# A change to a kernel

A Trainium2 kernel in Tile for eight cores. Each change is traced through the code before it is run; then its result is given, and at the end why.

## The inputs

From the reference program:

~~~python
kernel_name = 'mk_seq_preln_d1_jaxref_r8_dd3721'
_drawn_inputs = setup_float32
def setup_float32(seed: int=0):
    np.random.seed(seed)
    _w = jnp.asarray
    def _L0_attn_setup():
        import jax, jax.numpy as jnp
        import numpy as np
        B, L, D_IN, D_OUT, H, WIN = (1, 256, 128, 128, 16, 64)
        D_H = D_OUT // H
        key = jax.random.key(0)
        ks = jax.random.split(key, 5)
        s = 0.02
        return {'x': jax.random.normal(ks[0], (B, L, D_IN), dtype=jnp.float32), 'Wq': jax.random.normal(ks[1], (D_IN, D_OUT), dtype=jnp.float32) * s, 'Wk': jax.random.normal(ks[2], (D_IN, D_OUT), dtype=jnp.float32) * s, 'Wv': jax.random.normal(ks[3], (D_IN, D_OUT), dtype=jnp.float32) * s, 'Wo': jax.random.normal(ks[4], (D_OUT, D_IN), dtype=jnp.float32) * s}
    _L0_attn_in = _L0_attn_setup()
    def _L0_ffn_setup():
        import jax, jax.numpy as jnp
        import numpy as np
        TOP_K = 2
        CAPACITY_FACTOR = 1.0
        key = jax.random.key(0)
        ks = jax.random.split(key, 4)
        sl, bs, hs, ffn, E = (256, 8, 128, 512, 8)
        x = jax.random.normal(ks[0], (sl, bs, hs), dtype=jnp.float32)
        w_router = jax.random.normal(ks[1], (hs, E), dtype=jnp.float32) * 0.02
        w1 = jax.random.normal(ks[2], (E, hs, ffn), dtype=jnp.float32) * 0.02
        w2 = jax.random.normal(ks[3], (E, ffn, hs), dtype=jnp.float32) * 0.02
        bias = jnp.zeros((1, 1, hs), dtype=jnp.float32)
        return {'x': x, 'w_router': w_router, 'w1': w1, 'w2': w2, 'bias': bias}
    _L0_ffn_in = _L0_ffn_setup()
    _d = {'L0_attn_x': _L0_attn_in['x'], 'L0_attn_Wq': _L0_attn_in['Wq'], 'L0_attn_Wk': _L0_attn_in['Wk'], 'L0_attn_Wv': _L0_attn_in['Wv'], 'L0_attn_Wo': _L0_attn_in['Wo'], 'L0_ffn_w_router': _L0_ffn_in['w_router'], 'L0_ffn_w1': _L0_ffn_in['w1'], 'L0_ffn_w2': _L0_ffn_in['w2'], 'L0_ffn_bias': _L0_ffn_in['bias']}
    _x0 = _d['L0_attn_x']
    _d['L0_attn_x'] = jax.random.normal(jax.random.fold_in(jax.random.key(0), 1), (8, 1024, 128), dtype=_x0.dtype)
    del _x0
    return _d
def setup_float32(seed=0):
    import zlib
    import numpy as np
    out = dict(_drawn_inputs(seed))
    spreads = {'L0_ffn_bias': (0.0, 0.1)}
    factors = {'L0_attn_Wq': 8.0,
     'L0_attn_Wk': 8.0,
     'L0_attn_Wv': 8.0,
     'L0_attn_Wo': 7.971,
     'L0_ffn_w_router': 5.303,
     'L0_ffn_w1': 4.756,
     'L0_ffn_w2': 4.689}
    for name, (base, spread) in spreads.items():
        noise = np.random.default_rng([zlib.crc32(name.encode()), seed]).standard_normal(out[name].shape)
        drawn = base * np.exp(spread * noise) if base else spread * noise
        out[name] = jnp.asarray(drawn.astype(out[name].dtype))
    for name, factor in factors.items():
        out[name] = (out[name] * factor).astype(out[name].dtype)
    return out
def setup_inputs():
    return {k: jnp.asarray(v).astype(jnp.bfloat16) for k, v in setup_float32(0).items()}
~~~

## The kernel

This version passes the check below. Parts that the changes do not touch are left out, as marked.

~~~python
import ml_dtypes
import numpy as np
import concourse.bass as bass
from concourse import mybir
F32 = mybir.dt.float32
BF16 = mybir.dt.bfloat16
F16 = mybir.dt.float16
ALU = mybir.AluOpType
AF = mybir.ActivationFunctionType
AX = mybir.AxisListType
CORES = ("core_a", "core_b", "hbm")
SSCALE = 2.0**-16
def input_shard_spec():
    return {"L0_attn_x": (CORES, None, None)}
def _consts():
    p = np.arange(128)
    s = p // 32
    i = p % 32
    ident = np.eye(128)
    selT = (i[:, None] == i[None, :]).astype(np.float32)
    c = np.arange(96)
    age = c[None, :] - i[:, None]
    tri = np.where((age >= 0) & (age < 64), 0.0, -30000.0)
    tri4 = np.tile(tri, (1, 4))
# ... lines 25 to 28 left out
    iota = np.tile((1000 + np.arange(128))[None, :], (128, 1))
    lstrict = (p[:, None] < p[None, :]).astype(np.float32)
    cb = np.concatenate([lstrict, iota], 1).astype(np.float16)
    tb = np.tile(-1e-6 * np.arange(8), (128, 2))
# ... lines 33 to 39 left out
def kernel(tc, ins, outs):
# ... lines 41 to 44 left out
    Q = range(4)
    ET = mybir.EngineType
    with (
        tc.tile_pool(name="w", bufs=1) as wp,
        tc.tile_pool(name="act", bufs=1) as ap,
        tc.tile_pool(name="tmp", bufs=2) as tp,
        tc.tile_pool(name="psb", bufs=2, space=bass.MemoryType.PSUM) as pb,
        tc.tile_pool(name="psa", bufs=2, space=bass.MemoryType.PSUM) as pa,
        tc.tile_pool(name="pss", bufs=2, space=bass.MemoryType.PSUM) as pss,
    ):
        big = lambda: pb.tile([128, 2, 512], F32, name="big")
        accb = lambda: pa.tile([128, 512], F32, name="accb")
        sm = lambda: pss.tile([128, 512], F32, name="sm")
        sm16 = lambda: pss.tile([128, 1024], F16, name="sm16", tag="sm")
        xv = x[0].rearrange("(q p c) d -> p q c d", q=4, c=2)
        xsa = ap.tile([128, 4, 2, 128], BF16, name="xs")
        xs = [xsa[:, q] for q in Q]
        ca = wp.tile([128, 816], F16, name="ca")
        cf = wp.tile([128, 16], F32, name="cf")
        cb = wp.tile([128, 256], F16, name="cb")
        sones = wp.tile([128, 32], BF16, name="sones")
        wqkv = [wp.tile([128, 128], BF16, name=f"wqkv{k}") for k in range(4)]
        wr = wp.tile([128, 8], BF16, name="wr")
        bias = wp.tile([128, 128], BF16, name="bias")
        lt = wp.tile([128, 64], F32, name="lt")
        w1 = wp.tile([128, 8, 512], BF16, name="w1")
        w2 = wp.tile([128, 8, 4, 128], BF16, name="w2")
# ... lines 72 to 75 left out
        nc.sync.dma_start(out=wqkv[1][:], in_=ins["L0_attn_Wk"][:, :])
        nc.scalar.preload_act_table_set("natural_log_exp_and_others")
        nc.sync.dma_start(out=wqkv[2][:], in_=ins["L0_attn_Wv"][:, :])
        nc.sync.dma_start(out=ca[:, 128:816], in_=ca_d[:, 128:816])
# ... lines 80 to 99 left out
        ones = wp.tile([128, 128], F16, name="ones")
        mhalf = wp.tile([128, 2], F32, name="mhalf")
        nc.gpsimd.memset(mhalf[:], -0.5)
        eps = wp.tile([128, 1], F32, name="eps")
        nc.vector.memset(eps[:], 1e-5)
        nc.vector.memset(ones[:], 1.0)
        def bn(src):
            st = tp.tile([128, 2, 6], F32, name="st", bufs=4)
            mv = tp.tile([128, 2, 2], F32, name="mv", bufs=8)
            for c in range(2):
                nc.vector.bn_stats(out=st[:, c], in_=src[:, c])
            for c in range(2):
                nc.vector.bn_aggr(out=mv[:, c], in_=st[:, c])
            return mv
        def rstd_act(mv):
            r = tp.tile([128, 2], F32, name="rstd", bufs=8)
            nc.scalar.activation(r[:], mv[:, :, 1], AF.Ln, bias=eps[:])
            nc.scalar.activation(r[:], r[:], AF.Exp, scale=-0.5)
            return r
        def rstd_pool(mv):
            r = tp.tile([128, 2], F32, name="rstd", bufs=8)
            nc.gpsimd.tensor_scalar(out=r[:], in0=mv[:, :, 1], scalar1=1e-5, scalar2=None, op0=ALU.add)
            nc.gpsimd.tensor_tensor(out=r[:], in0=r[:], in1=mhalf[:], op=ALU.pow)
            return r
        def normalize(src, dst, mv, r):
            for c in range(2):
                nc.vector.tensor_scalar(
                    out=dst[:, c], in0=src[:, c], scalar1=mv[:, c, 0:1], scalar2=r[:, c : c + 1],
                    op0=ALU.subtract, op1=ALU.mult,
                )
        qT = [ap.tile([128, 320], F16, name=f"qT{q}") for q in Q]
        kx = [ap.tile([128, 8, 4, 32], F16, name=f"kx{q}") for q in Q]
        vx = [ap.tile([128, 8, 4, 4, 8], F16, name=f"vx{q}") for q in Q]
        kT = [ap.tile([128, 256], F16, name=f"kT{q}") for q in Q]
        vc = [ap.tile([128, 8, 4, 8], F16, name=f"vc{q}") for q in Q]
        xnT = [ap.tile([128, 256], F16, name=f"xnT{q}") for q in Q]
        nc.gpsimd.memset(qT[3][:, 256:320], 0.0)
        S = {}
        zr = wp.tile([128, 512], F16, name="zr")
        nc.vector.memset(zr[:], 0.0)
        def h_bn(q):
            S["mv", q] = bn(xs[q])
        def h_rs(q):
            S["r", q] = rstd_act(S["mv", q])
        def h_norm(q):
            xn = tp.tile([128, 2, 128], F16, name="xn", bufs=3)
            normalize(xs[q], xn, S["mv", q], S["r", q])
            S["xn", q] = xn
        def h_T(q):
            ps = sm16()
            for c in range(2):
                nc.tensor.transpose(ps[:, c * 128 : (c + 1) * 128], S["xn", q][:, c], ident)
            S["hps", q] = ps
        def h_xt(q):
            nc.vector.tensor_copy(
                out=xnT[q][:].rearrange("p (t c) -> p c t", c=2),
                in_=S["hps", q][:, 0:256].rearrange("p (c t) -> p c t", c=2),
            )
        def h_qk(q):
            ps = sm()
            S["qk", q] = ps
            nc.tensor.matmul(ps[:, 0:256], wqkv[0][:], xnT[q][:], start=True, stop=True)
            nc.tensor.matmul(ps[:, 256:512], wqkv[1][:], xnT[q][:], start=True, stop=True)
        def h_cp(q):
            ps = S["qk", q]
            nc.scalar.copy(kT[q][:], ps[:, 256:512])
            nc.scalar.copy(qT[q][:, 0:256], ps[:, 0:256])
            if q:
                nc.gpsimd.tensor_copy(out=qT[q - 1][:, 256:320], in_=qT[q][:, 0:64])
        def h_kx(q, lo=0, n=8):
            sh = [128, n, 4, 32]
            nc.vector.tensor_tensor(
                out=kx[q][:, lo : lo + n],
                in0=kT[q][:].rearrange("p (b i) -> p b i", i=32)[:, lo : lo + n].unsqueeze(2).broadcast_to(sh),
                in1=hm.unsqueeze(1).broadcast_to(sh), op=ALU.mult,
            )
        def h_v(q):
            ps = sm()
            for b in range(8):
                for s in range(4):
                    nc.tensor.matmul(
                        ps[32 * s : 32 * s + 32, 32 * b : 32 * b + 32], xnT[q][:, 32 * b : 32 * b + 32],
                        wqkv[2][:].rearrange("p (g s d) -> p g s d", g=4, s=4)[:, :, s], start=True, stop=True,
                    )
            S["v", q] = ps
        def h_vc(q, dve=False):
            ps = S["v", q]
            if dve:
                nc.vector.tensor_copy(out=vc[q][:].rearrange("p b g d -> p (b g d)"), in_=ps[:, 0:256])
            else:
                nc.scalar.copy(vc[q][:].rearrange("p b g d -> p (b g d)"), ps[:, 0:256])
        def h_vx(q):
            sh = [128, 32, 4, 8]
            nc.vector.tensor_tensor(
                out=vx[q][:].rearrange("p b g s d -> p (b g) s d"),
                in0=vc[q][:].rearrange("p b g d -> p (b g) d").unsqueeze(2).broadcast_to(sh),
                in1=vm.unsqueeze(1).broadcast_to(sh), op=ALU.mult,
            )
# ... lines 198 to 200 left out
        quads = [slice(32 * g, 32 * g + 32) for g in range(4)]
        def sc(G, gp):
            q, u = divmod(G, 2)
            ps = big()
            S["sc", G, gp] = ps
            for gg in range(2):
                r = quads[2 * gp + gg]
                nc.tensor.matmul(
                    ps[:, gg, 0:384].rearrange("p (j k c) -> p j k c", j=4, k=3)[:, :, 0:3:2],
                    selT[r], tri2[r], start=True, stop=False, skip_group_check=True,
                )
            for j in range(4):
                b = 4 * u + j
                for gg in range(2):
                    r = quads[2 * gp + gg]
                    nc.tensor.matmul(
                        ps[:, gg, j * 96 : (j + 1) * 96], kx[q][r, b].rearrange("p s i -> p (s i)"),
                        qT[q][r, b * 32 : b * 32 + 96], start=False, stop=True, skip_group_check=True,
                    )
        def ex_(G, gp):
            P = tp.tile([128, 2, 384], BF16, name="P", bufs=6)
            nc.scalar.activation(P[:], S["sc", G, gp][:, :, 0:384], AF.Exp, scale=8.0**-0.5)
            S["P", G, gp] = P
        def pv(G):
            q, u = divmod(G, 2)
            Ps = [S["P", G, 0], S["P", G, 1]]
            if u == 1 and q < 3:
                acc[q + 1] = accb()
            for j in range(4):
                b = 4 * u + j
                gb = 8 * q + b
                for qq in (q, q + 1):
                    lo, hi = max(32 * gb, 256 * qq), min(32 * gb + 96, 256 * qq + 256)
                    if lo >= hi or qq > 3:
                        continue
                    for k in range(2):
                        for g in range(4):
                            lhsT = vx[q][:, b, g].rearrange("p s d -> p (s d)") if k == 0 else sones[:]
                            oo = k * 256 - 256 * qq
                            nc.tensor.matmul(
                                acc[qq][quads[g], lo + oo : hi + oo], lhsT,
                                Ps[g // 2][:, g % 2, j * 96 + lo - 32 * gb : j * 96 + hi - 32 * gb],
                                start=(first[qq] < 4), stop=False, skip_group_check=True,
                            )
                            first[qq] += 1
        def warm(q, n):
            for k in range(n):
                nc.tensor.matmul(
                    acc[q][:], zr[:, 0:128], zr[:], start=(first[q] == 0), stop=False, skip_group_check=True
                )
        x2a = ap.tile([128, 4, 2, 128], F32, name="x2")
        xfa = ap.tile([128, 4, 2, 128], F16, name="xf")
        qva = ap.tile([128, 64, 2], F16, name="qv")
        x2, xf = [x2a[:, q] for q in Q], [xfa[:, q] for q in Q]
        sel = ap.tile([128, 4, 2, 8], F16, name="sel")
        lg = ap.tile([128, 4, 2, 8], F32, name="lg")
        m8 = ap.tile([128, 4, 2, 8], F32, name="m8")
        OHa = ap.tile([128, 4, 2, 8, 64], F16, name="OH")
        OH = [OHa[:, q] for q in Q]
        def p_ls(q):
            ls = tp.tile([128, 256], F32, name="ls", bufs=3)
            S["ls", q] = ls
            nc.scalar.activation(ls[:], acc[q][:, 256:512], AF.Ln)
            nc.scalar.activation(ls[:], ls[:], AF.Exp, scale=-1.0)
        def p_ctx(q):
            ls = S["ls", q]
            ctx = ap.tile([128, 256], F16, name=f"ctx{q}")
            nc.vector.scalar_tensor_tensor(
                out=ctx[:], in0=acc[q][:, 0:256], scalar=SSCALE, in1=ls[:], op0=ALU.mult, op1=ALU.mult
            )
            S["ctx", q] = ctx
        okr = ap.tile([128, 4, 256], F16, name="okr")
        bad = ap.tile([128, 1], mybir.dt.int32, name="bad")
        def p_pr(q):
            pr = tp.tile([128, 256], F16, name="pr", bufs=4)
            S["pr", q] = pr
            nc.vector.scalar_tensor_tensor(
                out=pr[:], in0=S["ls", q][:], scalar=2.0**60, in1=acc[q][:, 256:512], op0=ALU.min, op1=ALU.mult
            )
        def p_chk(q):
            pr = S["pr", q]
            cl = tp.tile([128, 256], F16, name="cl")
            nc.vector.tensor_scalar(out=cl[:], in0=pr[:], scalar1=0.95, scalar2=1.05, op0=ALU.max, op1=ALU.min)
            nc.vector.tensor_tensor(out=okr[:, q], in0=cl[:], in1=pr[:], op=ALU.is_equal)
        def r_ok():
            ps = sm()
            for q in Q:
                nc.tensor.matmul(ps[:, 0:256], ones[:], okr[:, q], start=(q == 0), stop=(q == 3))
            nc.vector.tensor_reduce(out=bad[:], in_=ps[:, 0:256], axis=AX.X, op=ALU.min)
        def r_bad(redo):
            rv = nc.values_load(bad[0:1, 0:1], min_val=0, max_val=512)
            with tc.If(rv < 512):
                t1 = lambda n, shape, dt=F16: tp.tile([128, *shape], dt, name="bd" + n, bufs=1)
                B = big()
                qa, ka, na = t1("qa", [1024]), t1("ka", [1088]), t1("na", [1088])
                qq, kq, nq = t1("qq", [128]), t1("kq", [192]), t1("nq", [192])
                km, fm, v, v4 = t1("km", [4, 192]), t1("fm", [192], F32), t1("v", [2, 128]), t1("v4", [2, 32])
                dn, sc_, mx, E = t1("dn", [4, 192], F32), t1("sc", [4, 192], F32), t1("mx", [4], F32), t1("E", [4, 192])
                su, PT, cx = t1("su", [4], F32), t1("PT", [2, 512]), t1("cx", [128])
                cA, cT, hg = t1("cA", [1024]), t1("cT", [256]), t1("hg", [4])
# ... lines 301 to 311 left out
                with tc.For_i(0, 8) as j:
# ... lines 313 to 315 left out
                    nc.vector.tensor_copy(out=nq[:], in_=na[:, bass.ds(j * 128, 192)])
                    nc.tensor.matmul(B[:, 0, 0:128], nq[:, 0:128], wqkv[2][:], start=True, stop=True)
                    nc.tensor.matmul(B[0:64, 1, 0:128], nq[:, 128:192], wqkv[2][:], start=True, stop=True)
                    nc.vector.tensor_copy(out=v[:, 0], in_=B[:, 0, 0:128])
                    nc.vector.tensor_copy(out=v[0:64, 1], in_=B[0:64, 1, 0:128])
                    with tc.For_i(0, 4) as g:
# ... lines 322 to 328 left out
                        for a in range(2):
                            nc.tensor.matmul(
                                B[:, a, 0:384].rearrange("p (s j) -> p s j", s=2), qq[:], km[:, 2 * a : 2 * a + 2],
                                start=True, stop=True,
                            )
                        for a in range(2):
# ... lines 335 to 361 left out
                        for s in range(4):
                            hs, ss = slice(8 * s, 8 * s + 8), slice(128 * s, 128 * s + 128)
                            nc.tensor.matmul(B[:, 0, hs], PT[:, 0, ss], v4[:, 0, hs], start=True, stop=False)
                            nc.tensor.matmul(B[:, 0, hs], PT[0:64, 1, ss], v4[0:64, 1, hs], start=False, stop=True)
                        nc.vector.tensor_copy(out=cx[:, bass.ds(g * 32, 32)], in_=B[:, 0, 0:32])
                    nc.tensor.transpose(tr[:, 0:128], cx[:], ident)
                    nc.vector.tensor_copy(out=cA[:, bass.ds(j * 128, 128)], in_=tr[:, 0:128])
                with tc.For_i(0, 4) as q:
                    nc.vector.tensor_copy(out=cT[:], in_=cA[:, bass.ds(q * 256, 256)])
                    nc.vector.tensor_copy(out=xsq[:], in_=xsa[:, bass.ds(q, 1)].rearrange("p a c d -> p (a c) d"))
                    for c in range(2):
                        nc.tensor.matmul(
                            B[:, 0, c * 128 : c * 128 + 128], cT[:].rearrange("p (t c) -> p c t", c=2)[:, c], wqkv[3][:],
                            start=True, stop=True,
                        )
                    nc.vector.tensor_tensor(
# ... lines 378 to 394 left out
                    for c in range(2):
                        nc.tensor.matmul(
                            B[:, 0, c * 8 : c * 8 + 8], xfT[:, c * 128 : (c + 1) * 128], wr[:], start=True, stop=True
                        )
                    nc.vector.tensor_tensor(out=lgq[:], in0=B[:, 0, 0:16], in1=cf[:], op=ALU.add)
# ... lines 400 to 406 left out
                    for dst, src in ((lg, lgq), (m8, mq), (sel, sq)):
                        nc.vector.tensor_copy(
                            out=dst[:, bass.ds(q, 1)].rearrange("p a c e -> p (a c e)"), in_=src[:]
                        )
                    nc.tensor.matmul(B[:, 0, 0:16], lstrict, sq[:], start=True, stop=True)
                    w2_ = lambda t: t.unsqueeze(2).broadcast_to([128, 16, 2])
                    nc.vector.scalar_tensor_tensor(
# ... lines 414 to 422 left out
                with tc.For_i(0, 1):
                    for f, *a in redo:
                        f(*a, B)
        def p_wo(q):
            ps = sm()
            S["pps", q] = ps
            for c in range(2):
                nc.tensor.matmul(
                    ps[:, c * 128 : c * 128 + 128], S["ctx", q][:].rearrange("p (t c) -> p c t", c=2)[:, c], wqkv[3][:],
                    start=True, stop=True,
                )
        def p_res(q):
            ps = S["pps", q]
            nc.vector.tensor_tensor(
                out=x2[q], in0=ps[:, 0:256].rearrange("p (c d) -> p c d", c=2), in1=xs[q], op=ALU.add
            )
            S["mv2", q] = bn(x2[q])
            S["r2", q] = rstd_pool(S["mv2", q])
        def p_norm(q):
            normalize(x2[q], xf[q], S["mv2", q], S["r2", q])
            nc.gpsimd.tensor_tensor(
                out=x2[q], in0=x2[q], in1=bias[:].unsqueeze(1).broadcast_to([128, 2, 128]), op=ALU.add
            )
        def p_T(q):
            xt_ps = S["pps", q][:, 256:384].bitcast(F16)
            for c in range(2):
                nc.tensor.transpose(xt_ps[:, c * 128 : (c + 1) * 128], xf[q][:, c], ident)
        def p_xf(q):
            ps = S["pps", q]
            xfT = tp.tile([128, 256], F16, name="xfT")
            S["xfT", q] = xfT
            nc.vector.tensor_copy(out=xfT[:], in_=ps[:, 256:384].bitcast(F16))
        def p_lg(q):
            ps = S["pps", q]
            xfT = S["xfT", q]
            for c in range(2):
                nc.tensor.matmul(
                    ps[:, 384 + c * 8 : 392 + c * 8], xfT[:, c * 128 : (c + 1) * 128], wr[:], start=True, stop=True
                )
        def p_rt(q):
            ps = S["pps", q]
            nc.vector.tensor_tensor(
                out=lg[:, q], in0=ps[:, 384:400].rearrange("p (c e) -> p c e", c=2),
                in1=cf[:].rearrange("p (c e) -> p c e", c=2), op=ALU.add,
            )
            for c in range(2):
                nc.vector.max(out=m8[:, q, c], in_=lg[:, q, c])
            nc.vector.tensor_tensor(
                out=sel[:, q], in0=lg[:, q], in1=m8[:, q, :, 1:2].broadcast_to([128, 2, 8]), op=ALU.is_ge
            )
        def p_rk(q):
            ps = S["pps", q]
            nc.tensor.matmul(
                ps[:, 448:464], lstrict, sel[:, q].rearrange("p c e -> p (c e)"), start=True, stop=True
            )
        def p_qv(q):
            ps = S["pps", q]
            qv = qva[:, 16 * q : 16 * q + 16]
            nc.vector.scalar_tensor_tensor(
                out=qv, in0=sel[:, q].rearrange("p c e -> p (c e)").unsqueeze(2).broadcast_to([128, 16, 2]), scalar=1000.0, in1=ps[:, 448:464].unsqueeze(2).broadcast_to([128, 16, 2]),
                op0=ALU.mult, op1=ALU.add,
            )
        def p_oh(q, eng=None):
            qv = qva[:, 16 * q : 16 * q + 16]
            (eng or nc.vector).tensor_tensor(
                out=OH[q].rearrange("p c e (j k) -> p (c e) j k", k=2), in0=qv.unsqueeze(2).broadcast_to([128, 16, 32, 2]),
                in1=iota[0].rearrange("p (j k) -> p j k", k=2).unsqueeze(1).broadcast_to([128, 16, 32, 2]), op=ALU.is_equal,
            )
        W16 = ap.tile([128, 64, 2], F16, name="W16")
        ct = ap.tile([128, 8], F32, name="ct")
        ovf = ap.tile([128, 5], mybir.dt.int32, name="ovf")
        cts = ap.tile([128, 8, 8], F32, name="cts")
        rks = ap.tile([128, 64], F32, name="rks")
        ex = ap.tile([128, 8, 8], F32, name="rex")
        def r_cnt():
            cps = sm()
            S["cps"] = cps
            nc.tensor.matmul(cps[:, 0:64], ones[:], sel[:].rearrange("p q c e -> p (q c e)"), start=True, stop=True)
        def r_send(cc, recv):
            cps = S["cps"]
            nc.vector.tensor_reduce(
                out=ct[:], in_=cps[:, 0:64].rearrange("p (a e) -> p e a", e=8), axis=AX.X, op=ALU.add
            )
            S["inc"] = cc.remote_dma_broadcast_einops(cts[:], ct[:], remote_sem=recv, repeat="R p f -> S p R f")
        def r_flag():
            nc.vector.tensor_reduce(
                out=ovf[:, 0:4], in_=S["cps"][:, 0:64].rearrange("p (q a) -> p q a", q=4), axis=AX.X, op=ALU.max
            )
            nc.vector.tensor_reduce(out=ovf[:, 4:5], in_=S["cps"][:, 0:64], axis=AX.X, op=ALU.max)
        def r_over():
            rv = nc.values_load(ovf[0:1, 4:5], min_val=0, max_val=128)
            with tc.If(rv > 64):
                op = lambda n, *shape: tp.tile([128, *shape], F16, name="ov" + n, bufs=1)
                B = big()
                oh, ow, xg, wt = op("h", 2, 8, 64), op("w", 2, 8, 64), op("x", 8, 2, 64), op("t", 8, 128)
                h = tp.tile([128, 8, 4, 128], BF16, name="ovg", bufs=1)
                ys = op("y", 8, 128)
                pairs = lambda t: t[:].rearrange("p c e (j k) -> p (c e) j k", k=2)
                wide = lambda t: t.unsqueeze(2).broadcast_to([128, 16, 32, 2])
                tps = B[:, 0].bitcast(F16)
                xq = op("f", 2, 128)
                with tc.For_i(0, 4) as q:
                    rq = nc.values_load(ovf[0:1, bass.ds(q, 1)], min_val=0, max_val=128)
                    with tc.If(rq > 64):
                        nc.vector.tensor_copy(out=xq[:], in_=xfa[:, bass.ds(q, 1)].rearrange("p a c d -> p (a c) d"))
                        nc.vector.tensor_tensor(
                            out=pairs(oh), in0=wide(qva[:, bass.ds(q * 16, 16)]),
                            in1=iota[1].rearrange("p (j k) -> p j k", k=2).unsqueeze(1).broadcast_to([128, 16, 32, 2]),
                            op=ALU.is_equal,
                        )
                        nc.vector.tensor_tensor(
                            out=pairs(ow), in0=pairs(oh), in1=wide(W16[:, bass.ds(q * 16, 16)]), op=ALU.mult
                        )
                        for e in range(8):
                            for c in range(2):
                                nc.tensor.transpose(tps[64 * c : 64 * c + 64, 128 * e : 128 * e + 128], ow[:, c, e], ident)
                        nc.vector.tensor_copy(out=wt[:].rearrange("p e t -> p (e t)"), in_=tps)
                        for c in range(2):
                            nc.tensor.matmul(
                                B[:, c], xq[:, c], oh[:, c].rearrange("p e j -> p (e j)"), start=True, stop=True
                            )
                        nc.scalar.copy(
                            xg[:].rearrange("p e c j -> p c e j"), B[:].rearrange("p c (e j) -> p c e j", e=8)
                        )
                        for e in range(8):
                            for f in range(4):
                                nc.tensor.matmul(
                                    B[:, e % 2, f * 128 : f * 128 + 128], w1[:, e].rearrange("p (f c) -> p c f", c=4)[:, f],
                                    xg[:, e].rearrange("p c j -> p (c j)"), start=True, stop=True,
                                )
                            nc.scalar.activation(
                                h[:, e].rearrange("p f s -> p (f s)"), B[:, e % 2], AF.Gelu_apprx_tanh
                            )
                        for e in range(8):
                            for f in range(4):
                                nc.tensor.matmul(
                                    B[:, e // 4, e % 4 * 128 : e % 4 * 128 + 128], h[:, e, f], w2[:, e, f],
                                    start=(f == 0), stop=(f == 3),
                                )
                        nc.vector.tensor_copy(out=ys[:].rearrange("p (a e) d -> p a (e d)", a=2), in_=B[:])
                        for e in range(8):
                            for c in range(2):
                                nc.tensor.matmul(
                                    B[:, c, 0:128], wt[64 * c : 64 * c + 64, e], ys[64 * c : 64 * c + 64, e],
                                    start=(e == 0), stop=(e == 7),
                                )
                        xr = x2a[:, bass.ds(q, 1)].rearrange("p a c d -> p (a c) d")
                        nc.vector.tensor_tensor(out=xr, in0=B[:, :, 0:128], in1=xr, op=ALU.add)
        def r_rank():
            sh = [128, 4, 2, 8]
            rps = sm()
            rv = rps[:, 0:64].rearrange("p (q c e) -> p q c e", q=4, c=2)
            for c in range(2):
                nc.tensor.matmul(
                    rv, lstrict, sel[:, :, c : c + 1].broadcast_to(sh), start=(c == 0), stop=False, skip_group_check=True
                )
            nc.tensor.matmul(rv[:, :, 1], ident, sel[:, :, 0], start=False, stop=False, skip_group_check=True)
            for q in range(3):
                for c in range(2):
                    nc.tensor.matmul(
                        rps[:, 16 * (q + 1) : 64], ones[:],
                        sel[:, q, c : c + 1].broadcast_to([128, 2 * (3 - q), 8]),
                        start=False, stop=False, skip_group_check=True,
                    )
            nc.vector.tensor_copy(out=rks[:], in_=rps[:, 0:64])
        def r_soft():
            l3 = lg[:].rearrange("p q c e -> p (q c) e")
            m3 = m8[:].rearrange("p q c e -> p (q c) e")
            d = tp.tile([128, 8, 8], F32, name="rd")
            nc.vector.tensor_tensor(out=d[:], in0=l3, in1=m3[:, :, 0:1].broadcast_to([128, 8, 8]), op=ALU.subtract)
            t = tp.tile([128, 8, 8], F32, name="rt")
            tanh = nc.scalar.activation(t[:], d[:], AF.Tanh, scale=0.5)
            nc.vector.tensor_scalar(out=d[:], in0=t[:], scalar1=-1.0, scalar2=1.0, op0=ALU.mult, op1=ALU.add)
            nc.vector.reciprocal(out=d[:], in_=d[:])
            nc.vector.scalar_tensor_tensor(out=ex[:], in0=t[:], scalar=1.0, in1=d[:], op0=ALU.add, op1=ALU.mult)
            se = tp.tile([128, 8], F32, name="se")
            nc.vector.tensor_reduce(out=se[:], in_=ex[:], axis=AX.X, op=ALU.add)
            nc.vector.reciprocal(out=se[:], in_=se[:])
            s3 = sel[:].rearrange("p q c e -> p (q c) e")
            nc.vector.tensor_tensor(out=ex[:], in0=ex[:], in1=se[:].unsqueeze(2).broadcast_to([128, 8, 8]), op=ALU.mult)
            nc.vector.tensor_tensor(out=ex[:], in0=ex[:], in1=s3, op=ALU.mult)
        def r_valid(cc, recv):
            cc.wait_inc(recv, S["inc"], acquire=[cts[:]])
            cm = tp.tile([128, 8, 8], F32, name="cm")
            nc.vector.tensor_tensor(out=cm[:], in0=cts[:], in1=lt[:].rearrange("p (a b) -> p a b", a=8), op=ALU.mult)
            base = tp.tile([128, 8], F32, name="base")
            nc.vector.tensor_reduce(out=base[:], in_=cm[:].rearrange("p r e -> p e r"), axis=AX.X, op=ALU.add)
            rk = tp.tile([128, 8, 8], F32, name="rk")
            nc.vector.tensor_tensor(
                out=rk[:], in0=rks[:].rearrange("p (a e) -> p a e", e=8),
                in1=base[:].unsqueeze(1).broadcast_to([128, 8, 8]), op=ALU.add,
            )
            nc.vector.scalar_tensor_tensor(
                out=W16[:], in0=rk[:].rearrange("p a e -> p (a e)").unsqueeze(2).broadcast_to([128, 64, 2]), scalar=2047.5,
                in1=ex[:].rearrange("p a e -> p (a e)").unsqueeze(2).broadcast_to([128, 64, 2]), op0=ALU.is_lt, op1=ALU.mult,
            )
        mine = [ap.tile([128, 256], BF16, name=f"mine{q}") for q in Q]
        every = [ap.tile([128, 8, 256], BF16, name=f"every{q}") for q in Q]
        def f_gather(q, ps=None):
            if ps is None:
                S["xg", q] = tp.tile([128, 8, 2, 64], F16, name="xg")
                ps = big()
            S["gps", q] = ps
            for c in range(2):
                nc.tensor.matmul(
                    ps[:, c], xf[q][:, c], OH[q][:, c].rearrange("p e j -> p (e j)"), start=True, stop=True
                )
        def f_xg(q, ps=None):
            ps, xg = S["gps", q], S["xg", q]
            nc.scalar.copy(xg[:].rearrange("p e c j -> p c e j"), ps[:].rearrange("p c (e j) -> p c e j", e=8))
        def f_up(q, e2, ps=None):
            if ps is None:
                ps = big()
                S["h", q, e2] = tp.tile([128, 2, 4, 128], BF16, name="hT", bufs=12)
            for ee in range(2):
                e = 2 * e2 + ee
                for f in range(4):
                    nc.tensor.matmul(
                        ps[:, ee, f * 128 : f * 128 + 128], w1[:, e].rearrange("p (f c) -> p c f", c=4)[:, f],
                        S["xg", q][:, e].rearrange("p c j -> p (c j)"), start=True, stop=True,
                    )
            h = S["h", q, e2]
            nc.scalar.activation(h[:].rearrange("p a f s -> p a (f s)"), ps[:], AF.Gelu_apprx_tanh)
        def f_ow(q):
            ow = tp.tile([128, 2, 8, 64], F16, name="ow")
            S["ow", q] = ow
            nc.vector.tensor_tensor(
                out=ow[:].rearrange("p c e (j k) -> p (c e) j k", k=2),
                in0=OH[q].rearrange("p c e (j k) -> p (c e) j k", k=2),
                in1=W16[:, 16 * q : 16 * q + 16].unsqueeze(2).broadcast_to([128, 16, 32, 2]), op=ALU.mult,
            )
        def f_oht(q):
            tps = sm16()
            S["tps", q] = tps
            for e in range(8):
                for c in range(2):
                    nc.tensor.transpose(
                        tps[64 * c : 64 * c + 64, 128 * e : 128 * e + 128], S["ow", q][:, c, e], ident
                    )
        def f_ohc(q):
            OHT = tp.tile([128, 8, 128], F16, name="OHT")
            nc.vector.tensor_copy(out=OHT[:].rearrange("p e t -> p (e t)"), in_=S["tps", q][:])
            S["OHT", q] = OHT
        def f_down(q, e2, ps=None):
            if e2 % 2 == 0 and ps is None:
                S["y", q, e2 // 2] = accb()
            yv = S["y", q, e2 // 2][:].rearrange("p (e d) -> p e d", e=4)
            for ee in range(2):
                e = 2 * e2 + ee
                for f in range(4):
                    nc.tensor.matmul(
                        yv[:, e % 4], S["h", q, e2][:, ee, f], w2[:, e, f], start=(f == 0), stop=(f == 3)
                    )
        def f_ys(q, e4):
            if e4 == 0:
                S["ys", q] = tp.tile([128, 8, 128], F16, name="ys", bufs=3)
            nc.vector.tensor_copy(
                out=S["ys", q][:, 4 * e4 : 4 * e4 + 4], in_=S["y", q, e4][:].rearrange("p (e d) -> p e d", e=4)
            )
        def f_comb(q):
            ops = big()
            S["ops", q] = ops
            for e in range(8):
                for c in range(2):
                    nc.tensor.matmul(
                        ops[:, c, 0:128], S["OHT", q][64 * c : 64 * c + 64, e], S["ys", q][64 * c : 64 * c + 64, e],
                        start=(e == 0), stop=(e == 7),
                    )
        def f_out(q):
            ops = S["ops", q]
            nc.vector.tensor_tensor(
                out=mine[q][:].rearrange("p (c d) -> p c d", c=2), in0=ops[:, :, 0:128], in1=x2[q], op=ALU.add
            )
        def ship(q, cc, sem):
            inc = cc.remote_dma_broadcast_einops(every[q][:], mine[q][:], remote_sem=sem, repeat="R p f -> S p R f")
            cc.wait_inc(sem, inc, acquire=[every[q][:]])
            nc.sync.dma_start(
                out=out[:, 256 * q : 256 * q + 256, :].rearrange("r (p c) d -> p r (c d)", c=2), in_=every[q][:]
            )
        with tc.collective(
            replica_groups=[list(range(8))], shared_outs=[cts[:]] + [e[:] for e in every], sems=5
        ) as cc, tc.manual_schedule(engines={ET.PE, ET.Activation, ET.DVE}):
            warm(0, 8)
            h_bn(0)
            h_bn(1)
            h_rs(0)
            h_rs(1)
            h_norm(0)
            h_T(0)
            warm(0, 1)
            h_xt(0)
            h_qk(0)
            h_norm(1)
            h_T(1)
            h_v(0)
            h_cp(0)
            h_vc(0)
            h_xt(1)
            h_qk(1)
            warm(0, 2)
            h_kx(0, 0, 4)
            h_cp(1)
            sc(0, 0)
            sc(0, 1)
            ex_(0, 0)
            h_kx(0, 4, 4)
            h_bn(2)
            h_bn(3)
            h_v(1)
            warm(0, 2)
            ex_(0, 1)
            h_vx(0)
            h_kx(1)
            h_rs(2)
            h_rs(3)
            h_vc(1)
            sc(1, 0)
            sc(1, 1)
            ex_(1, 0)
            ex_(1, 1)
            h_norm(2)
            h_T(2)
            h_norm(3)
            warm(0, 1)
            pv(0)
            h_xt(2)
            h_vx(1)
            h_T(3)
            sc(2, 0)
            h_qk(2)
            h_cp(2)
            sc(2, 1)
            ex_(2, 0)
            ex_(2, 1)
            h_xt(3)
            h_kx(2)
            warm(0, 1)
            pv(1)
            h_qk(3)
            h_v(2)
            sc(3, 0)
            warm(1, 1)
            sc(3, 1)
            h_cp(3)
            h_vc(2, True)
            ex_(3, 0)
            ex_(3, 1)
            h_vx(2)
            h_kx(3)
            warm(1, 1)
            pv(2)
            h_v(3)
            h_vc(3, True)
            sc(4, 0)
            p_ls(0)
            p_ctx(0)
            p_pr(0)
            ex_(4, 0)
            sc(4, 1)
            ex_(4, 1)
            h_vx(3)
            warm(1, 2)
            pv(3)
            p_wo(0)
            p_res(0)
            sc(5, 0)
            warm(2, 1)
            p_ls(1)
            p_ctx(1)
            p_pr(1)
            ex_(5, 0)
            sc(5, 1)
            ex_(5, 1)
            warm(2, 1)
            pv(4)
            p_wo(1)
            p_norm(0)
            p_chk(0)
            p_T(0)
            p_xf(0)
            p_res(1)
            sc(6, 0)
            p_lg(0)
            p_rt(0)
            warm(2, 1)
            sc(6, 1)
            ex_(6, 0)
            ex_(6, 1)
            pv(5)
            p_rk(0)
            p_norm(1)
            p_chk(1)
            p_qv(0)
            sc(7, 0)
            p_T(1)
            p_ls(2)
            p_oh(0)
            p_ctx(2)
            p_pr(2)
            ex_(7, 0)
            warm(3, 1)
            sc(7, 1)
            ex_(7, 1)
            p_wo(2)
            pv(6)
            p_xf(1)
            p_res(2)
            p_lg(1)
            p_rt(1)
            warm(3, 1)
            f_gather(0)
            f_xg(0)
            pv(7)
            p_rk(1)
            p_ls(3)
            nc.scalar.preload_act_table_set("gelu_apprx_tanh_and_others")
            p_norm(2)
            p_chk(2)
            p_ctx(3)
            p_pr(3)
            p_qv(1)
            f_up(0, 0)
            p_T(2)
            p_wo(3)
            p_oh(1)
            p_xf(2)
            p_res(3)
            p_lg(2)
            f_gather(1)
            p_rt(2)
            p_rk(2)
            f_xg(1)
            f_up(0, 1)
            p_norm(3)
            p_chk(3)
            p_T(3)
            p_qv(2)
            f_down(0, 0)
            p_xf(3)
            r_ok()
            p_lg(3)
            f_up(0, 2)
            p_rt(3)
            f_down(0, 1)
            r_bad([(f_gather, 0), (f_xg, 0), (f_up, 0, 0), (f_gather, 1), (f_xg, 1), (f_up, 0, 1), (f_down, 0, 0), (f_up, 0, 2), (f_down, 0, 1)])
            r_cnt()
            p_rk(3)
            r_send(cc, cc.sems[0])
            r_flag()
            p_qv(3)
            f_ys(0, 0)
            f_up(0, 3)
            f_down(0, 2)
            p_oh(2)
            f_up(1, 0)
            f_down(0, 3)
            r_rank()
            f_ys(0, 1)
            r_soft()
            f_up(1, 1)
            f_down(1, 0)
            f_gather(2)
            f_xg(2)
            f_up(1, 2)
            f_down(1, 1)
            f_ys(1, 0)
            p_oh(3)
            f_up(1, 3)
            f_down(1, 2)
            f_up(2, 0)
            f_down(1, 3)
            r_valid(cc, cc.sems[0])
            r_over()
            f_ow(0)
            f_ys(1, 1)
            f_up(2, 1)
            f_oht(0)
            f_ohc(0)
            f_down(2, 0)
            f_gather(3)
            f_xg(3)
            f_up(2, 2)
            f_ow(1)
            f_comb(0)
            f_out(0)
            ship(0, cc, cc.sems[1])
            f_down(2, 1)
            f_ys(2, 0)
            f_oht(1)
            f_up(2, 3)
            f_ohc(1)
            f_down(2, 2)
            f_ow(2)
            f_up(3, 0)
            f_comb(1)
            f_out(1)
            ship(1, cc, cc.sems[2])
            f_down(2, 3)
            f_ys(2, 1)
            f_ow(3)
            f_up(3, 1)
            f_oht(2)
            f_ohc(2)
            f_down(3, 0)
            f_up(3, 2)
            f_comb(2)
            f_out(2)
            ship(2, cc, cc.sems[3])
            f_down(3, 1)
            f_ys(3, 0)
            f_oht(3)
            f_ohc(3)
            f_up(3, 3)
            f_down(3, 2)
            f_down(3, 3)
            f_ys(3, 1)
            f_comb(3)
            f_out(3)
            ship(3, cc, cc.sems[4])
~~~

## The check

Each version is built for the chip and then run in the instruction-level simulator with its race detector on. The run must end, and the outputs must be finite and agree with the reference within bounds. A version can fail by a data race, a semaphore race, a deadlock, NaN or inf, wrong values, a read of memory that it has not written, or a refusal by the build. The simulator fills memory that was never written with NaN and refuses most reads of bytes that still belong to an earlier tile. Tile gives a tile its slot at its first write; tiles of one tag take their slots in the order in which the code first writes them, while other ready work may be reordered; a deadlock over slots is found when the kernel is built.

## Change 1, to the kernel above

~~~diff
--- before.py
+++ after.py
@@ -702,7 +702,14 @@
         with tc.collective(
             replica_groups=[list(range(8))], shared_outs=[cts[:]] + [e[:] for e in every], sems=5
         ) as cc, tc.manual_schedule(engines={ET.PE, ET.Activation, ET.DVE}):
-            warm(0, 8)
+            warm(0, 1)
+            warm(0, 1)
+            warm(0, 1)
+            warm(0, 1)
+            warm(0, 1)
+            warm(0, 1)
+            warm(0, 1)
+            warm(0, 1)
             h_bn(0)
             h_bn(1)
             h_rs(0)
@@ -719,7 +726,8 @@
             h_vc(0)
             h_xt(1)
             h_qk(1)
-            warm(0, 2)
+            warm(0, 1)
+            warm(0, 1)
             h_kx(0, 0, 4)
             h_cp(1)
             sc(0, 0)
@@ -729,213 +737,207 @@
             h_bn(2)
             h_bn(3)
             h_v(1)
-            warm(0, 2)
+            warm(0, 1)
+            warm(0, 1)
             ex_(0, 1)
             h_vx(0)
             h_kx(1)
             h_rs(2)
             h_rs(3)
             h_vc(1)
-            sc(1, 0)
+            h_norm(2)
             sc(1, 1)
-            ex_(1, 0)
-            ex_(1, 1)
-            h_norm(2)
+            sc(2, 0)
+            pv(0)
             h_T(2)
             h_norm(3)
-            warm(0, 1)
-            pv(0)
+            h_T(3)
+            ex_(1, 1)
             h_xt(2)
+            h_xt(3)
+            ex_(2, 0)
+            sc(1, 0)
+            h_qk(2)
             h_vx(1)
-            h_T(3)
-            sc(2, 0)
-            h_qk(2)
+            ex_(1, 0)
+            h_v(3)
             h_cp(2)
             sc(2, 1)
-            ex_(2, 0)
             ex_(2, 1)
-            h_xt(3)
+            pv(1)
+            p_ls(0)
+            h_vc(3, True)
+            h_v(2)
             h_kx(2)
-            warm(0, 1)
-            pv(1)
+            h_vx(3)
+            sc(3, 1)
+            sc(3, 0)
+            h_vc(2, True)
+            ex_(3, 1)
+            pv(2)
+            p_ctx(0)
             h_qk(3)
-            h_v(2)
-            sc(3, 0)
+            ex_(3, 0)
+            p_wo(0)
+            sc(4, 1)
+            sc(4, 0)
             warm(1, 1)
-            sc(3, 1)
+            h_vx(2)
             h_cp(3)
-            h_vc(2, True)
-            ex_(3, 0)
-            ex_(3, 1)
-            h_vx(2)
+            p_pr(0)
+            pv(3)
+            p_res(0)
+            ex_(4, 1)
+            ex_(4, 0)
+            sc(5, 1)
+            p_ls(1)
+            sc(5, 0)
+            pv(4)
+            p_chk(0)
             h_kx(3)
-            warm(1, 1)
-            pv(2)
-            h_v(3)
-            h_vc(3, True)
-            sc(4, 0)
-            p_ls(0)
-            p_ctx(0)
-            p_pr(0)
-            ex_(4, 0)
-            sc(4, 1)
-            ex_(4, 1)
-            h_vx(3)
-            warm(1, 2)
-            pv(3)
-            p_wo(0)
-            p_res(0)
-            sc(5, 0)
-            warm(2, 1)
-            p_ls(1)
+            p_norm(0)
             p_ctx(1)
+            p_T(0)
+            p_wo(1)
             p_pr(1)
+            p_xf(0)
+            sc(6, 0)
+            ex_(5, 1)
             ex_(5, 0)
-            sc(5, 1)
-            ex_(5, 1)
-            warm(2, 1)
-            pv(4)
-            p_wo(1)
-            p_norm(0)
-            p_chk(0)
-            p_T(0)
-            p_xf(0)
+            p_lg(0)
             p_res(1)
-            sc(6, 0)
-            p_lg(0)
             p_rt(0)
-            warm(2, 1)
             sc(6, 1)
+            pv(5)
             ex_(6, 0)
+            warm(3, 1)
+            p_rk(0)
+            p_qv(0)
             ex_(6, 1)
-            pv(5)
-            p_rk(0)
+            sc(7, 0)
+            p_ls(2)
+            sc(7, 1)
             p_norm(1)
-            p_chk(1)
-            p_qv(0)
-            sc(7, 0)
-            p_T(1)
-            p_ls(2)
+            pv(6)
             p_oh(0)
             p_ctx(2)
+            ex_(7, 0)
+            p_T(1)
+            p_xf(1)
+            f_gather(0)
+            p_lg(1)
             p_pr(2)
-            ex_(7, 0)
+            ex_(7, 1)
+            p_rt(1)
+            p_chk(1)
+            p_wo(2)
+            pv(7)
+            f_xg(0)
+            p_rk(1)
+            p_qv(1)
             warm(3, 1)
-            sc(7, 1)
-            ex_(7, 1)
-            p_wo(2)
-            pv(6)
-            p_xf(1)
+            p_ls(3)
+            p_oh(1)
+            p_ctx(3)
+            nc.scalar.preload_act_table_set("gelu_apprx_tanh_and_others")
+            f_up(0, 0)
+            f_gather(1)
             p_res(2)
-            p_lg(1)
-            p_rt(1)
-            warm(3, 1)
-            f_gather(0)
-            f_xg(0)
-            pv(7)
-            p_rk(1)
-            p_ls(3)
-            nc.scalar.preload_act_table_set("gelu_apprx_tanh_and_others")
+            p_pr(3)
+            p_wo(3)
+            p_res(3)
             p_norm(2)
-            p_chk(2)
-            p_ctx(3)
-            p_pr(3)
-            p_qv(1)
-            f_up(0, 0)
-            p_T(2)
-            p_wo(3)
-            p_oh(1)
-            p_xf(2)
-            p_res(3)
-            p_lg(2)
-            f_gather(1)
-            p_rt(2)
-            p_rk(2)
             f_xg(1)
             f_up(0, 1)
+            f_down(0, 0)
+            f_up(1, 0)
+            p_T(2)
+            p_chk(2)
+            p_xf(2)
+            f_up(1, 1)
+            p_lg(2)
+            f_down(0, 1)
             p_norm(3)
+            p_rt(2)
+            p_T(3)
             p_chk(3)
-            p_T(3)
+            f_up(0, 2)
+            p_rk(2)
+            f_down(1, 0)
+            p_xf(3)
+            p_lg(3)
             p_qv(2)
-            f_down(0, 0)
-            p_xf(3)
+            p_rt(3)
+            p_oh(2)
+            f_up(0, 3)
             r_ok()
-            p_lg(3)
-            f_up(0, 2)
-            p_rt(3)
-            f_down(0, 1)
-            r_bad([(f_gather, 0), (f_xg, 0), (f_up, 0, 0), (f_gather, 1), (f_xg, 1), (f_up, 0, 1), (f_down, 0, 0), (f_up, 0, 2), (f_down, 0, 1)])
+            p_rk(3)
+            p_qv(3)
+            f_up(1, 2)
+            p_oh(3)
+            f_down(1, 1)
+            f_up(1, 3)
+            r_bad([(f_gather, 0), (f_xg, 0), (f_gather, 1), (f_xg, 1), (f_up, 0, 0), (f_up, 0, 1), (f_up, 0, 2), (f_up, 0, 3), (f_up, 1, 0), (f_up, 1, 1), (f_up, 1, 2), (f_up, 1, 3), (f_down, 0, 0), (f_down, 0, 1), (f_down, 1, 0), (f_down, 1, 1)])
+            f_ys(0, 0)
+            f_gather(3)
+            f_ys(1, 0)
             r_cnt()
-            p_rk(3)
+            r_rank()
             r_send(cc, cc.sems[0])
+            f_down(0, 2)
+            f_xg(3)
+            r_soft()
+            f_gather(2)
             r_flag()
-            p_qv(3)
-            f_ys(0, 0)
-            f_up(0, 3)
-            f_down(0, 2)
-            p_oh(2)
-            f_up(1, 0)
+            f_down(1, 2)
+            f_xg(2)
+            f_up(3, 0)
+            f_down(1, 3)
+            f_ys(1, 1)
+            f_up(2, 0)
             f_down(0, 3)
-            r_rank()
+            f_up(3, 1)
             f_ys(0, 1)
-            r_soft()
-            f_up(1, 1)
-            f_down(1, 0)
-            f_gather(2)
-            f_xg(2)
-            f_up(1, 2)
-            f_down(1, 1)
-            f_ys(1, 0)
-            p_oh(3)
-            f_up(1, 3)
-            f_down(1, 2)
-            f_up(2, 0)
-            f_down(1, 3)
+            f_down(3, 0)
+            f_up(2, 1)
             r_valid(cc, cc.sems[0])
+            f_down(2, 0)
+            f_ow(1)
+            f_up(2, 2)
+            f_ow(0)
+            f_down(3, 1)
+            f_up(3, 2)
+            f_ys(3, 0)
+            f_oht(1)
+            f_oht(0)
+            f_ohc(1)
+            f_up(3, 3)
+            f_ohc(0)
+            f_ow(2)
+            f_up(2, 3)
+            f_down(2, 1)
+            f_oht(2)
+            f_comb(0)
+            f_comb(1)
+            f_ow(3)
+            f_down(2, 2)
+            f_ys(2, 0)
+            f_down(2, 3)
+            f_down(3, 2)
+            f_down(3, 3)
+            f_ohc(2)
+            f_oht(3)
             r_over()
-            f_ow(0)
-            f_ys(1, 1)
-            f_up(2, 1)
-            f_oht(0)
-            f_ohc(0)
-            f_down(2, 0)
-            f_gather(3)
-            f_xg(3)
-            f_up(2, 2)
-            f_ow(1)
-            f_comb(0)
+            f_out(1)
+            f_ys(2, 1)
             f_out(0)
             ship(0, cc, cc.sems[1])
-            f_down(2, 1)
-            f_ys(2, 0)
-            f_oht(1)
-            f_up(2, 3)
-            f_ohc(1)
-            f_down(2, 2)
-            f_ow(2)
-            f_up(3, 0)
-            f_comb(1)
-            f_out(1)
+            f_ys(3, 1)
+            f_ohc(3)
             ship(1, cc, cc.sems[2])
-            f_down(2, 3)
-            f_ys(2, 1)
-            f_ow(3)
-            f_up(3, 1)
-            f_oht(2)
-            f_ohc(2)
-            f_down(3, 0)
-            f_up(3, 2)
             f_comb(2)
+            f_comb(3)
             f_out(2)
+            f_out(3)
             ship(2, cc, cc.sems[3])
-            f_down(3, 1)
-            f_ys(3, 0)
-            f_oht(3)
-            f_ohc(3)
-            f_up(3, 3)
-            f_down(3, 2)
-            f_down(3, 3)
-            f_ys(3, 1)
-            f_comb(3)
-            f_out(3)
             ship(3, cc, cc.sems[4])
~~~

### Trace

1. The hunks in order.
 - Hunk 1: `warm(0, 8)` becomes eight `warm(0, 1)`, on acc[0] (tag accb).
 - Hunk 2: `warm(0, 2)` is split in two, same bank.
 - Hunk 3: the second `warm(0, 2)` is split, and the rest of the schedule is reordered. This touches the tags big (2 slots of two banks), accb (2), sm (2, shared with sm16), P (6), hT (12), xg, ow, OHT (2 each) and ys (3), plus qT, kx, vx, the redo list, and the place of `r_over()`. Several warm calls disappear. No function body, shape or semaphore index changes.

2. Do the split warms alter the start flags? `warm` has `start=(first[q] == 0)` and never increments first. Eight calls of n=1 issue the same matmuls as one call of n=8. The three removed `warm(0, 1)`/`warm(1, …)`/`warm(2, …)` kinds add only products of zr, which is zero. The kept `warm(1, 1)` comes after pv(1), and `warm(3, 1)` after pv(5), where `acc[q + 1] = accb()` has run. pv(5) reaches acc[3] at gb=22 (704 to 800, so 768 to 800), so first[3]>0 and the warm does not restart the bank. Values are unchanged.

3. Do the scores read unwritten bytes? sc(2,0) has q=1, u=0 and its last read is `qT[q][r, 96:192]`, written by h_cp(1). sc(1,0) reads up to column 320 of qT[0], whose tail the GpSimd copy in h_cp(1) writes. sc(3,·) needs the tail of qT[1], from h_cp(2), which precedes it. sc(5,·) needs the tail of qT[2], from h_cp(3), listed before pv(3) and so before sc(5,1). kx[2] precedes sc(4,1), and kx[3] precedes sc(6,0). vx[2] precedes pv(4), and vx[3] is written very early. Every read has its producer ahead.

4. Are all P tiles there for each pv, and do six slots suffice? The exps run in the order (0,0), (0,1), (1,1), (2,0), (1,0), (2,1), (3,1). The seventh needs pv(0), listed long before. pv(7) follows ex_(7,0) and ex_(7,1). Nothing sticks here.

5. accb, two slots.
 - acc[2] is first written in pv(3). It needs p_ls(0), p_ctx(0), p_pr(0), and all three stand before it.
 - acc[3], in pv(5), needs p_pr(1): before it.
 - acc[0] is complete after pv(1), so p_ls(0) there reads a finished sum. p_ls(1) comes after pv(3).
 - y(0,0) and y(1,0) take the slots of acc[2] and acc[3] after p_pr(2) and p_pr(3).
 - y(0,1) follows f_ys(0,0), and y(1,1) follows f_ys(1,0). y(3,0) follows f_ys(0,1), and y(2,0) follows f_ys(1,1).
 - y(2,1), in f_down(2,2), takes the slot freed by f_ys(3,0). y(3,1) follows f_ys(2,0).
 This rotation is free of cycles.

6. sm, two slots. h_T(2) and h_T(3) take both, and h_xt(2) and h_xt(3) free them before h_qk(2). h_v(3) takes the other slot. h_v(2) comes after h_cp(2) and h_vc(3). p_wo(0) shares with h_qk(3), and p_wo(1) follows h_cp(3). p_wo(2) follows p_qv(0), p_wo(3) follows p_qv(1), and r_ok follows p_qv(2). r_cnt and r_rank take the slots of r_ok and pps 3, both finished by then. f_oht(1) and f_oht(0) run after r_flag and the rks copy. No wait runs backwards.

7. Does the redo list match? Before r_bad the code now calls f_gather and f_xg for q=0,1, all eight f_up for q=0,1, and f_down (0,0), (0,1), (1,0), (1,1). The list names exactly these, with producers before consumers. Their S entries exist, and y(0,0) and y(1,0) are still live because f_ys comes after. p_qv(3), p_oh(2) and p_oh(3) now run before r_bad. Whether the left-out lines 414 to 422 rewrite OH for all four q is not printed, though the loop does run q from 0 to 3.

8. Small tags. xg(3) and xg(2) replace xg(0) and xg(1) after their last reads. The thirteenth hT, f_up(2,2), comes after all eight downs of q=0,1. ys 2 is the fourth ys and needs f_comb(0), which is listed before f_ys(2,0). The third OHT, f_ohc(2), needs f_comb(1) or f_comb(0), both listed before it. ow(2) and ow(3) follow f_oht(1) and f_oht(0). These all turn over.

9. big, two slots, first part. sc(6,0) stands before ex_(5,1), so TensorE waits there for ScalarE. ScalarE reaches ex_(5,1) after p_ls(1), whose input pv(3) is already issued, and sc(5,1) precedes sc(6,0). That wait ends. sc(7,0) follows ex_(6,0), f_gather(0) follows ex_(7,0), and f_up(0,0) follows f_xg(0) and ex_(7,1). In r_bad, `B = big()` comes when every earlier f_up has had its gelu.

10. big, last part. The list reads:
 `f_comb(0)`, `f_comb(1)`, `f_ow(3)`, `f_down(2, 2)`, `f_ys(2, 0)`, `f_down(2, 3)`, `f_down(3, 2)`, `f_down(3, 3)`, `f_ohc(2)`, `f_oht(3)`, `r_over()`, `f_out(1)`, `f_ys(2, 1)`, `f_out(0)`.
 f_comb has `ops = big()` and writes it with matmuls, so the two calls occupy both slots. The only reader of ops is f_out: `in0=ops[:, :, 0:128]` on VectorE. Both f_out calls come after r_over.

11. Does r_over need a slot of big? It has `B = big()`, with `tps = B[:, 0].bitcast(F16)`. B's first write is the transpose `nc.tensor.transpose(tps[64 * c : …` inside the If. It needs a third slot while ops 0 and ops 1 hold both.

12. Can a release come first? A slot is freed only after f_out(0) or f_out(1). VectorE is under `tc.manual_schedule(engines={ET.PE, ET.Activation, ET.DVE})`, so f_out stays behind the If. The If holds VectorE work of its own, such as the oh comparison, the ow product, the copy to wt, and the final add into x2a. Further, f_out reads `x2[q]`, which r_over writes through x2a, so f_out depends on the block anyway. The circle is: B waits for f_out, and f_out waits for the end of the If that contains B's write. In the earlier version r_over stood before f_comb(0), where no ops tile was live.

13. Does it matter that `rv > 64` may be false at run time? The slot is assigned when the kernel is built, and the block's instructions exist whether or not it is taken. The circle does not depend on data.

14. After this point, f_comb(2) and f_comb(3) follow f_out(1) and f_out(0), and each ship(q) follows its own f_out(q) with its own sems[q+1]. No further fault was found there.

15. Weighing: the dataflow, the accumulators, the redo list and the other tags hold on the printed lines. The one fault is a circular wait over tag big at r_over, certain on every schedule that keeps the written order, and met at build. The forecast is a deadlock.

Verdict before the run: it deadlocks (chance of passing: 3 in 100).

### Result

The version deadlocked.

~~~text
concourse.bass_interp.DeadlockException: Deadlock detected!
Tile big_1955 (needed by I-1954, BassTileConditionalBlock from kernel.py::514) is waiting for a slot of tag 'big' (without tag= or offset=, a tile's tag is its name) of pool 'psb' (bufs=2); all of that tag's slots are held by big_1849, big_1866.
If the tiles on a line above must be live at the same time, raise bufs= for their tag or give some of them another tag.
Core 0, ins I-2103, InstTensorTensor from kernel.py::693 deadlocked waiting for instruction I-2102, InstTensorTensor from kernel.py::570 to complete in instruction I-2103
Core 0, ins I-2103, InstTensorTensor from kernel.py::693 deadlocked waiting for instruction I-1954, BassTileConditionalBlock from kernel.py::514 to start in instruction I-2103
Core 0, ins I-2104, InstTensorCopy from kernel.py::679 deadlocked waiting for instruction I-2103, InstTensorTensor from kernel.py::693 to start in instruction I-2104
Core 0, ins I-2105, InstTensorTensor from kernel.py::693 deadlocked waiting for instruction I-2102, InstTensorTensor from kernel.py::570 to complete in instruction I-2105
Core 0, ins I-2105, InstTensorTensor from kernel.py::693 deadlocked waiting for instruction I-2104, InstTensorCopy from kernel.py::679 to start in instruction I-2105
Core 0, ins I-2106, InstRemoteDMABroadcastHostgenTriggerAnt from kernel.py::697 deadlocked waiting for instruction I-2105, InstTensorTensor from kernel.py::693 to complete in instruction I-2106
Core 0, ins I-2107, InstRemoteWaitInc from kernel.py::698 deadlocked waiting for instruction I-2106, InstRemoteDMABroadcastHostgenTriggerAnt from kernel.py::697 to complete in instruction I-2107
Core 0, ins I-2108, InstDMACopy from kernel.py::699 deadlocked waiting for instruction I-2107, InstRemoteWaitInc from kernel.py::698 to complete in instruction I-2108
Core 0, ins I-2109, InstTensorCopy from kernel.py::679 deadlocked waiting for instruction I-2105, InstTensorTensor from kernel.py::693 to start in instruction I-2109
[cut]
~~~

## Trying a fix

Steps 10 to 12 found it: big_1849 and big_1866 are the ops tiles of f_comb(0) and f_comb(1), big_1955 is B, needed by I-1954, the If of r_over at line 514. I-2103, f_out's addition at line 693, waits for I-1954. The r_over call must precede both f_comb calls.

~~~diff
--- before.py
+++ after.py
@@ -918,4 +918,5 @@
             f_down(2, 1)
             f_oht(2)
+            r_over()
             f_comb(0)
             f_comb(1)
@@ -928,5 +929,4 @@
             f_ohc(2)
             f_oht(3)
-            r_over()
             f_out(1)
             f_ys(2, 1)
~~~

Before f_comb(0) the two latest big tiles belong to f_up(3, 3) and f_up(2, 3), whose gelus are already listed, so B gets a slot. The block still follows r_valid and r_flag and still adds into x2a before any f_out. Both ops tiles then end at f_out(1) and f_out(0), ahead of f_comb(2). No tile or count is added. The main remaining risk is a hidden fault, likely around r_bad's left-out lines. Chance of passing: 88 in 100.

The patched version passed the check.

The run confirms that the moved call lets the build finish and that the rest of the reordering passes; the patched version was not run on a chip. The patch cures the fault and keeps the rest of the change; it gives up only the late place of `r_over()`. The cause's "must precede both f_comb calls" is too strong: between `f_comb(0)` and `f_comb(1)` one `big` slot would also serve B.

## Why change 1 failed

The rule that decides the case is that a block needing a slot of a full tag cannot be ordered ahead of every reader that could free one, whether by the written order of an engine or by what those readers depend on. It comes from `bufs=2` in the code and from the build's message. Before the change `r_over()` stood ahead of `f_comb(0)`, where every earlier `big` tile already had its reader ahead of the block.

The trace in hindsight. Steps 10 to 12 decided it and hold. Recounted: the thirteenth `hT` is `f_up(2, 2)`, the fourth `ys` is q=2, and gb=22 does reach acc[3] at 768 to 800.

Step 7 left one doubt on left-out lines, whether the block of `r_bad` rewrites OH for all four q. The patched version passed with `p_qv(3)`, `p_oh(2)` and `p_oh(3)` still before `r_bad`, but that pass does not show whether the block was taken, so it does not settle the doubt.

To carry over. When a reordering moves a conditional block that takes a pool tile, count the tiles of that tag still unread at its new place, and check whether their readers stand behind the block on a manually scheduled engine or depend on what it writes.
